# A change to a kernel

A Trainium2 kernel in Tile. Each change is traced through the code before it is run; then its result is given, and at the end why.

## The inputs

From the reference program:

~~~python
kernel_name = 'mk_adj_resnorm_d4_adj_64_5ca39a'
~~~

The reference program's inputs, by name, type and shape:

~~~text
x: float32 [8, 2048, 64]
adj: float32 [2048, 2048]
L0_gnn_embedding: float32 [2048, 16]
L0_gnn_weight: float32 [16, 3, 64, 64]
L0_gnn_bias: float32 [16, 64]
L1_gnn_H: float32 [2048, 64]
L1_gnn_W: float32 [64, 64]
L1_gnn_W_ind: float32 [64, 64]
L1_gnn_a_node: float32 [64]
L1_gnn_a_gn: float32 [64]
L1_gnn_a_ge: float32 [64]
L1_gnn_fcW: float32 [64, 128]
L1_gnn_fcb: float32 [128]
L1_gnn_av: float32 [128]
L2_gnn_weight_self: float32 [64, 64]
L2_gnn_weight_neighbor: float32 [64, 64]
L2_gnn_bias: float32 [64]
L3_gnn_W: float32 [64, 64]
~~~

## The kernel

This version passes the check below. Parts that the changes do not touch are left out, as marked.

~~~python
from contextlib import ExitStack, contextmanager
import concourse.bass as bass
from concourse import mybir
import concourse.tile as tile
from concourse.masks import make_identity
from concourse._compat import with_exitstack
F32 = mybir.dt.float32
F32R = mybir.dt.float32r
AF = mybir.ActivationFunctionType
ALU = mybir.AluOpType
AX = mybir.AxisListType
PSUM = bass.MemoryType.PSUM
DRAM = bass.MemoryType.DRAM
B, N, C, E, D, K, J = 8, 2048, 64, 64, 16, 3, 128
P = 128
NT = N // P
NQ, QW = 4, 512
NP = B // 2
BC = B * C
# ... lines 20 to 25 left out
    def __init__(self, tiles, per=1):
        self.tiles, self.per = tiles, per
# ... lines 28 to 33 left out
def r_(ap):
    return ap.bitcast(F32R)
@with_exitstack
def kernel_body(
# ... lines 38 to 41 left out
    at: bass.AP,
# ... lines 43 to 61 left out
):
    nc = tc.nc
    const = ctx.enter_context(tc.tile_pool(name="const", bufs=1))
    ident = const.tile([P, P], F32, tag="ident", name="ident")
    make_identity(nc, ident)
    ones = const.tile([P, P], F32, tag="ones", name="ones")
    nc.vector.memset(ones, 1.0)
# ... lines 69 to 72 left out
    cols_of = {
        k: const.tile([P, NT], F32, tag=k, name=k)
        for k in ("s1", "s2", "sdeg", "dinv", "dinv2", "sdinv")
# ... lines 76 to 86 left out
    def layernorm(ln, r, dst, name, swap=False, mhalf=None):
# ... lines 88 to 94 left out
        nc.scalar.activation(sq, r, AF.Square, scale=C ** -0.5)
# ... lines 96 to 98 left out
        if mhalf is not None:
# ... lines 100 to 116 left out
    def transpose(dst, src):
        nc.tensor.matmul(dst, src, ident, start=True, stop=True, is_transpose=True)
# ... lines 119 to 128 left out
    def poly_sum(ps_p, srcs, w_sb, emb_sb, j, ncols, r3):
        for bq in range(2):
            for dq in range(4):
                pp = ps_p.tile([P, 2, 2, 4 * C], F32, tag="pp", name=f"pp_{j}_{bq}_{dq}")
                for pl in range(2):
                    for k, src in enumerate(srcs):
                        for h in range(2):
                            rs = slice(h * 64, (h + 1) * 64)
# ... lines 137 to 152 left out
    def program_order():
        traced = nc.cur_bb.bb.instructions
        before = traced[-1]
        yield
        start = next(k for k in reversed(range(len(traced))) if traced[k] is before) + 1
        last = {}
        for ins in traced[start:]:
            if ins.engine in (
                mybir.EngineType.PE, mybir.EngineType.DVE, mybir.EngineType.Activation,
                mybir.EngineType.Pool,
            ):
                if ins.engine in last:
                    tc.add_manual_dep(
                        ins, last[ins.engine].name,
                        mybir.DependencyInfo(
                            mybir.DependencyClass.NoSync, mybir.DependencyReason.DATA
                        ),
                        reason="program_order",
                    )
                last[ins.engine] = ins
# ... lines 173 to 181 left out
    def lists_flag(box, tot, pm, w, an, avc):
# ... lines 183 to 185 left out
        part = box[:, NT:2 * NT + E + 3]
        nc.vector.memset(part, 0.0)
        nc.vector.tensor_scalar(part[:, 0:NT], cnt, -3.0, 0.0, op0=ALU.add, op1=ALU.max)
        yield
        nc.vector.tensor_reduce(
            part[:, NT:NT + E], pm.rearrange("p t e -> p e t"), AX.X, ALU.add
# ... lines 192 to 194 left out
        nc.vector.tensor_reduce(part[:, NT + E:NT + E + 1], cnt, AX.X, ALU.add)
        nc.vector.scalar_tensor_tensor(
            part[:, NT + E + 1:NT + E + 2], avc, -1.0, avc, op0=ALU.mult, op1=ALU.max
        )
        yield
        sq = part[0:C, NT + E + 2:NT + E + 3]
# ... lines 201 to 206 left out
        nc.tensor.matmul(tot, ones, part, start=True, stop=True)
        good = box[:, 172:172 + NT + E + 3]
        for lo, hi, bound, op in (
            (0, NT, 128.5, ALU.is_lt),
            (NT, NT + E, 0.5, ALU.is_gt),
            (NT + E, NT + E + 1, 0.5, ALU.is_lt),
            (NT + E + 1, NT + E + 2, 40.0, ALU.is_lt),
            (NT + E + 2, NT + E + 3, 25.0, ALU.is_lt),
        ):
            nc.vector.tensor_scalar(good[:, lo:hi], tot[:, lo:hi], bound, None, op0=op)
        yield
        nc.vector.tensor_reduce(fine, good, AX.X, ALU.min)
    scr = ctx.enter_context(tc.tile_pool(name="scr", bufs=1, space=DRAM))
    masks = [scr.tile([P, NT, P], F32, tag=f"m{j}", name=f"mask_{j}") for j in range(NT)]
    kept = [scr.tile([P, BC], F32, tag=f"k{j}", name=f"kept_{j}") for j in range(NT)]
    s_row = scr.tile([1, N], F32, tag="s_row", name="s_row")
    lists = {
        k: [scr.tile(shape, F32, tag=f"{k}{q}", name=f"{k}_{q}") for q in range(NQ)]
        for k, shape in (
            ("oh01", [P, QW]), ("oh23", [P, QW]), ("S", [P, 4, P]), ("pT", [E, QW])
        )
    }
    kept_i = [
        [scr.tile([P, BC], F32, tag=f"i{j}_{k}", name=f"kept_i_{j}_{k}") for k in range(2)]
        for j in range(NT - 3)
    ]
    def memberships(pre, ps, pm, fcw_sb, fcb_sb, fcg_sb):
        nc.sync.dma_start(pm, hyp.rearrange("(t p) e -> p t e", p=P))
        order01 = pre.tile([P, 1], F32, tag="order01", name="order01")
        nc.vector.memset(order01[0:64], 1.0)
        nc.vector.memset(order01[64:128], 2.0)
        tri = pre.tile([E, 2, E], F32, tag="tri", name="tri")
        for h in range(2):
            nc.gpsimd.affine_select(
                out=r_(tri[:, h, :]), in_=ones[0:E, 0:E], compare_op=ALU.is_ge, fill=0.0,
                base=0, pattern=[[1, E]], channel_multiplier=-1,
            )
        ltri = pre.tile([P, P], F32, tag="ltri", name="ltri")
        nc.gpsimd.affine_select(
            out=ltri, in_=ones, compare_op=ALU.is_gt, fill=0.0, base=0,
            pattern=[[1, P]], channel_multiplier=-1,
        )
        iota = pre.tile([P, 2, P], F32, tag="iota", name="iota")
        nc.gpsimd.iota(
            iota[:, 0, :], pattern=[[1, P]], base=0, channel_multiplier=0,
            allow_small_or_imprecise_dtypes=True,
        )
        nc.gpsimd.tensor_scalar(iota[:, 1, :], iota[:, 0, :], 4.0, None, op0=ALU.add)
        cnt3, base3, end3 = (
            pre.tile([P, NT], F32, tag=k, name=k) for k in ("cnt3", "base3", "end3")
        )
        yield
        nc.vector.tensor_scalar(pm, pm, 0.0, None, op0=ALU.is_gt)
        yield
        nc.vector.tensor_reduce(cnt3, pm, AX.X, ALU.add)
        nc.vector.tensor_scalar(cnt3, cnt3, -3.0, 0.0, op0=ALU.add, op1=ALU.max)
        yield
        pb = ps.tile([P, QW], F32, tag="sp", name="pb")
        nc.tensor.matmul(pb[:, 0:NT], ltri, cnt3, start=True, stop=True)
        nc.tensor.matmul(
            pb[:, NT:NT + 1], fcw_sb[0:C], ones[0:C, 0:1], start=True, stop=True
        )
        yield
        nc.vector.tensor_copy(base3, pb[:, 0:NT])
        nc.vector.tensor_tensor(end3, base3, cnt3, ALU.add)
        nc.vector.tensor_tensor(fcg_sb, fcb_sb, pb[:, NT:NT + 1], ALU.subtract)
        for q in range(NQ):
            raw = pre.tile([P, QW], F32, tag="pT_raw", name=f"pT_raw_{q}")
            for h in range(2):
                nc.sync.dma_start(raw[h * 64:(h + 1) * 64], hypt[:, q * QW:(q + 1) * QW])
            pT = pre.tile([P, QW], F32, tag="pT", name=f"pT_{q}")
            nc.vector.tensor_scalar(r_(pT), raw, 0.0, None, op0=ALU.is_gt)
            nc.sync.dma_start(lists["pT"][q], pT[0:E])
            yield
            pf = ps.tile([P, QW], F32, tag="sp", name=f"pf_{q}")
            nc.tensor.matmul(
                pf, r_(tri.rearrange("p h e -> p (h e)")), r_(pT[0:E]), start=True, stop=True
            )
            yield
            pfm = raw
            nc.vector.tensor_tensor(pfm, pf, pT, ALU.mult)
            oh01 = pre.tile([P, QW], F32, tag="oh01", name=f"oh01_{q}")
            nc.vector.tensor_scalar(r_(oh01), pfm, order01, None, op0=ALU.is_equal)
            nc.sync.dma_start(lists["oh01"][q], oh01)
            oh23 = pre.tile([P, QW], F32, tag="oh23", name=f"oh23_{q}")
            nc.vector.tensor_scalar(r_(oh23[0:64]), pfm[0:64], 3.0, None, op0=ALU.is_equal)
            S = pre.tile([P, 4, P], F32, tag="S", name=f"S_{q}")
            yield
            for t in range(4):
                j = 4 * q + t
                cols = slice(t * P, (t + 1) * P)
                sm = ps.tile([P, QW], F32, tag="sp", name=f"sm_{j}")
                nc.tensor.matmul(
                    sm[:, 0:E], r_(pT[0:E, cols]), r_(tri[:, 0, :]), start=True, stop=True
                )
                nc.vector.tensor_scalar(
                    r_(S[:, t, :]), iota[:, 0, :], base3[:, j:j + 1], None, op0=ALU.is_ge
                )
                nc.vector.scalar_tensor_tensor(
                    r_(S[:, t, :]), iota[:, 0, :], end3[:, j:j + 1], S[:, t, :],
                    op0=ALU.is_lt, op1=ALU.mult,
                )
                yield
                rk = pre.tile([P, 2, E], F32, tag="rk", name=f"rk_{j}")
                for h in range(2):
                    nc.vector.scalar_tensor_tensor(
                        r_(rk[:, h, :]), sm[:, 0:E], base3[:, j:j + 1], pm[:, j, :],
                        op0=ALU.add, op1=ALU.mult,
                    )
                yield
                nc.tensor.matmul(
                    sm[:, P:2 * P], r_(rk.rearrange("p h e -> p (h e)")), r_(S[:, t, :]),
                    start=True, stop=True,
                )
                yield
                nc.vector.tensor_tensor(
                    r_(oh23[64:128, cols]), sm[64:128, P:2 * P], iota[64:128, 1, :], ALU.is_equal
                )
            nc.sync.dma_start(lists["oh23"][q], oh23)
            nc.sync.dma_start(lists["S"][q], S)
            yield
    def first_product(own, pre, rawp, mskp, y_hi, y_lo, prepare):
        sb = pre.tile([P, N], F32, tag="sb", name="sb")
        x_hi, x_lo = buffer(own, 0, "x_hi"), buffer(own, 1, "x_lo")
        with tc.tile_pool(name="acc0", bufs=7, space=PSUM) as ps_acc, tc.tile_pool(
            name="sm0", bufs=1, space=PSUM
        ) as ps_s:
            def split_x(g, h):
                raw = rawp.tile([P, 2, QW], F32, tag="raw", name=f"xraw_{g}_{h}")
                lo = g * QW + h * 2 * P
                nc.sync.dma_start(
                    raw, xn[lo:lo + 2 * P, :].rearrange("(t p) c -> p t c", p=P)
                )
                for t in range(2):
                    j = 4 * g + 2 * h + t
                    nc.scalar.copy(r_(x_hi[:, j, :]), raw[:, t, :])
                    nc.vector.tensor_tensor(
# ... lines 344 to 391 stand in the diff
                            nc.tensor.matmul(
                                sp[:, jj:jj + 1], sb[0:1, j * P:(j + 1) * P], ones[0:1, 0:1],
# ... lines 394 to 409 stand in the diff
    def layer1(
        stack, own, wts, fcw_sb, fcb_sb, av_sb, fcg_sb, vecs, pm, es, hgr, aggp, agg_st, h_sb,
        i_hi, i_lo, mask_tile, times_mask,
    ):
        l1 = stack.enter_context(tc.tile_pool(name="fl1", bufs=1))
        minus1 = l1.tile([P, 1], F32, tag="minus1", name="minus1")
        nc.vector.memset(minus1, -1.0)
        mhalf = l1.tile([P, B], F32, tag="mhalf", name="mhalf")
        nc.vector.memset(mhalf, -0.5)
        oh01 = l1.tile([P, N], F32, tag="oh01", name="oh01")
        oh23 = l1.tile([P, N], F32, tag="oh23", name="oh23")
        S = l1.tile([P, NT, P], F32, tag="S", name="S")
        agg_hi, agg_lo = (
            l1.tile([P, BC], F32, tag=f"agg{i}", name=f"agg_{i}") for i in range(2)
        )
        ext = l1.tile([P, 2, 2, B], F32, tag="ext", name="ext")
        with tc.tile_pool(name="fa", bufs=2) as fa:
            pT = fa.tile([E, N], F32, tag="pT", name="pT", bufs=1)
            for q in range(NQ):
                cols = slice(q * QW, (q + 1) * QW)
                nc.sync.dma_start(pT[:, cols], lists["pT"][q])
                nc.sync.dma_start(oh01[:, cols], lists["oh01"][q])
                nc.sync.dma_start(S[:, 4 * q:4 * q + 4, :], lists["S"][q])
                nc.sync.dma_start(oh23[:, cols], lists["oh23"][q])
            stage1 = ExitStack()
            ps_tr, ps_mm = (
                stage1.enter_context(tc.tile_pool(name=n, bufs=k, space=PSUM))
                for n, k in (("ftr", 1), ("fmm", 1))
            )
            with program_order():
                md = fa.tile([P, NT, 2, E], F32, tag="md", name="md", bufs=1)
                for q in range(NQ):
                    t = slice(4 * q, 4 * q + 4)
                    nc.gpsimd.tensor_copy(
                        md[:, t], pm[:, t].unsqueeze(2).to_broadcast([P, 4, 2, E])
                    )
                denp = ps_tr.tile([P, B], F32, tag="den", name="denp")
                for j in range(NT):
                    nc.tensor.matmul(
                        denp, md[:, j].rearrange("p h e -> p (h e)"), es[:, j, :],
                        start=j == 0, stop=j == NT - 1,
                    )
                rden = fa.tile([P, B], F32, tag="rden", name="rdene", bufs=1)
                nc.vector.tensor_scalar(rden, denp, TINY, None, op0=ALU.max)
                nc.vector.reciprocal(rden, rden)
                agg = fa.tile([P, BC], F32, tag="hs", name="agg", bufs=3)
                nc.vector.tensor_tensor(b_view(agg), b_view(aggp), bcast(rden), ALU.mult)
                he = fa.tile([P, BC], F32, tag="xT", name="he")
                nc.scalar.activation(he, agg, AF.Exp)
                nagg_hi, nagg_lo = (
                    own.tile([P, BC], F32, tag=f"b0_{k}", name=f"nagg_{k}") for k in (11, 15)
                )
                def halves(hi, lo, f, c):
                    s = slice(0 if c else 64, P)
                    nc.vector.tensor_scalar(r_(hi[s]), agg[s], f, c, op0=ALU.mult, op1=ALU.add)
                    full = fa.tile([P, BC], F32, tag="full", name="full", bufs=1)
                    nc.vector.tensor_scalar(full[s], agg[s], f, c, op0=ALU.mult, op1=ALU.add)
                    nc.vector.tensor_tensor(r_(lo[s]), full[s], hi[s], ALU.subtract)
# ... lines 468 to 476 left out
                for h in range(2):
                    rs = slice(h * 64, (h + 1) * 64)
                    nc.tensor.matmul(fc[:, h, :], fcw_sb[rs], heT[rs], start=True, stop=True)
                th = fa.tile([P, 2, QW], F32, tag="the", name="the", bufs=1)
# ... lines 481 to 486 left out
                sp = ps_tr.tile([P, QW], F32, tag="sm", name="sep")
                for b in range(B):
                    nc.tensor.matmul(
                        sp[:, b:b + 1], th[:, b % 2, (b // 2) * P:(b // 2 + 1) * P], av_sb,
# ... lines 491 to 493 left out
                nc.vector.tensor_scalar(ese, sp[:, 0:B], TOP, None, op0=ALU.min)
# ... lines 495 to 497 left out
                nc.vector.tensor_copy(r_(ese2[:, 0, :]), ese)
                nc.vector.tensor_tensor(r_(ese2[:, 1, :]), ese, ese2[:, 0, :], ALU.subtract)
                dn = ps_tr.tile([P, NT, 2, B], F32, tag="tr", name="dnp")
                for j in range(NT):
                    nc.tensor.matmul(
                        dn[:, j].rearrange("p k b -> p (k b)"), r_(pT[0:E, j * P:(j + 1) * P]),
                        r_(ese2[0:E].rearrange("p k b -> p (k b)")), start=True, stop=True,
                    )
                for h in range(2):
                    s = slice(h * 64, (h + 1) * 64)
# ... lines 508 to 530 left out
        ps_g = stack.enter_context(tc.tile_pool(name="fg", bufs=1, space=PSUM))
        ps_m = stack.enter_context(tc.tile_pool(name="fm", bufs=2, space=PSUM))
        ps_s = stack.enter_context(tc.tile_pool(name="fs", bufs=1, space=PSUM))
        ps_acc = stack.enter_context(tc.tile_pool(name="fi", bufs=1, space=PSUM))
        ps_fc = stack.enter_context(tc.tile_pool(name="ff", bufs=1, space=PSUM))
        extv = ext.rearrange("p u k b -> p (u k b)")
        def units(j, dst):
            cols = slice(j * P, (j + 1) * P)
            sm = ps_s.tile([P, QW], F32, tag="sm", name=f"sx_{j}")
            for i in range(2):
                nc.tensor.matmul(
                    sm[:, P + 32 * i:P + 32 * i + 32], (oh01, oh23)[i][:, cols], extv,
                    start=True, stop=True,
                )
            nc.tensor.matmul(
                sm[:, P + 64:P + 80], S[:, j, :], hgr[:, j].rearrange("p k b -> p (k b)"),
                start=True, stop=True,
            )
            transpose(sm[:, 0:P], S[:, j, :])
            yield "sx"
            ST = small("ST", f"ST_{j}", (P, P), 3)
            nc.scalar.copy(ST, sm[:, 0:P])
            ex = small("ex", f"ex_{j}", (P, 5, 2, B))
            nc.scalar.copy(ex.rearrange("p u k b -> p (u k b)"), sm[:, P:P + 80])
# ... lines 555 to 565 left out
            nc.scalar.activation(tau, gate, AF.Tanh, scale=0.5)
            tau3 = small("tau3", f"tau3_{j}")
            nc.scalar.activation(tau3, tau[:, 3, :], AF.Copy, bias=1.0)
# ... lines 569 to 577 left out
            for i in range(2):
                gp = ps_g.tile([P, 2, BC], F32, tag="g", name=f"gp_{j}_{i}")
                for u in range(2):
                    rs = slice(u * 64, (u + 1) * 64)
                    for part in (agg_hi, agg_lo):
                        nc.tensor.matmul(
                            gp[:, u, :], r_((oh01, oh23)[i][rs, cols]), r_(part[rs]),
                            start=part is agg_hi, stop=part is agg_lo,
# ... lines 586 to 592 left out
                nc.vector.scalar_tensor_tensor(
                    d[:, 0:n], h_sb[:, j, :].unsqueeze(1).to_broadcast([P, n, BC]), 1.0,
                    gp[:, 0:n], op0=ALU.add, op1=ALU.subtract,
# ... lines 596 to 604 left out
                if i == 0:
                    dp = ps_m.tile([P, BC], F32, tag="m", name=f"dp_{j}")
                    nc.tensor.matmul(dp, S[:, j, :], h_sb[:, j, :], start=True, stop=False)
                    for part in (nagg_hi, nagg_lo):
                        nc.tensor.matmul(
                            dp, r_(oh23[64:128, cols]), r_(part[64:128]),
                            start=False, stop=part is nagg_lo,
                        )
                    yield "dp"
                    for b in range(B):
                        bc = slice(b * C, (b + 1) * C)
                        nc.scalar.activation(
                            d2[:, 1, bc], dp[:, bc], AF.Copy, scale=tau3[:, b:b + 1]
# ... lines 618 to 636 left out
        def industry(j):
            a = mask_tile(mjp, j, "l1")
            acc = ps_acc.tile([P, BC], F32, tag="acc", name=f"ind_{j}")
            for mt in range(NT):
                times_mask(acc, a, i_hi, i_lo, mt)
                if mt % 2 == 1:
                    yield "i"
            sdeg = cols_of["sdeg"][:, j:j + 1]
            ind = row("ind", f"ind_{j}")
            nc.scalar.activation(ind, acc, AF.Copy, scale=sdeg)
# ... lines 647 to 649 left out
            nc.vector.scalar_tensor_tensor(
                dlt, acc, sdeg, g_of[j], op0=ALU.mult, op1=ALU.subtract
# ... lines 652 to 654 left out
        def mix_and_norm(j):
# ... lines 656 to 663 left out
            for i, src in enumerate((g, ind)):
                mv = ps_m.tile([P, BC], F32, tag="m", name=f"trm_{j}_{i}")
                for pr in range(NP):
                    pc = slice(pr * P, (pr + 1) * P)
# ... lines 668 to 676 left out
                for h in range(2):
                    rs = slice(h * 64, (h + 1) * 64)
# ... lines 679 to 683 left out
            nc.vector.tensor_tensor(th, fc, th, ALU.subtract)
            yield "sub"
            df = ps_s.tile([P, QW], F32, tag="sm", name=f"df_{j}")[:, 0:B]
# ... lines 687 to 693 left out
            nc.scalar.activation(sw, df, AF.Tanh, scale=0.5)
# ... lines 695 to 709 left out
            nc.scalar.activation(sq, r, AF.Square, scale=C ** -0.5)
# ... lines 711 to 718 left out
            for b in range(B):
                bc = slice(b * C, (b + 1) * C)
                nc.scalar.activation(x2[:, j, bc], r[:, bc], AF.Copy, scale=rstd[:, b:b + 1])
# ... lines 722 to 734 left out
        def run(who, j, whats):
            for what in whats.split():
                if 0 <= j < NT:
                    got = next(who[j])
                    assert got == what, (j, got, what)
        with program_order():
# ... lines 741 to 751 left out
    def layer0(
        own, l0s, rawp, mskp, ps_acc, ps_tr, ps_p, w_sb, emb_sb, bias_sb, bad, deg, y_hi, y_lo,
        layer1s,
    ):
# ... lines 756 to 761 left out
        def tile(tag, name, shape=(P, BC), bufs=2):
            if tag not in homes:
                return l0s.tile(list(shape), F32, tag=tag, name=name, bufs=bufs)
            turn[tag] = turn.get(tag, -1) + 1
            home = homes[tag][turn[tag] % len(homes[tag])]
            return own.tile(list(shape), F32, tag=f"b0_{home}", name=name)
        def load_adj(j):
            raws[j] = []
            for h in range(2):
                raw = rawp.tile([P, 8, P], F32, tag="raw", name=f"adj_{j}_{h}")
                for k in range(2):
                    nc.sync.dma_start(
                        raw[:, 4 * k:4 * k + 4, :],
                        at[j // 4, 2 * h + k][:, :, (j % 4) * P:(j % 4 + 1) * P],
                    )
                raws[j].append(raw)
            srow[j] = tile("srow", f"srow_{j}", (P, P), 3)
            nc.sync.dma_start(srow[j], s_row[0, j * P:(j + 1) * P].partition_broadcast(P))
        def load_x(j):
            ncols = slice(j * P, (j + 1) * P)
# ... lines 782 to 788 left out
        def mask(j, h):
            m = mskp.tile([P, 8, P], F32, tag="m", name=f"msk_{j}_{h}")
            nc.vector.tensor_scalar(r_(m), raws[j][h], 0.0, None, op0=ALU.is_gt)
# ... lines 792 to 812 left out
        def first_terms(j):
            y1 = tile("y1", f"y1_{j}")
            nc.gpsimd.tensor_tensor(y1, y_hi[:, j, :], y_lo[:, j, :], ALU.add)
# ... lines 816 to 835 left out
        def product(j):
            acc = ps_acc.tile([P, BC], F32, tag="acc", name=f"y2p_{j}")
            for mt in range(NT):
                for part in (y_hi, y_lo):
                    nc.tensor.matmul(
                        acc, r_(msk[j, mt // 8][:, mt % 8, :]), r_(part[:, mt, :]),
                        start=mt == 0 and part is y_hi, stop=mt == NT - 1 and part is y_lo,
                    )
                if mt == NT - 1:
                    y2 = tile("y2", f"y2_{j}")
                    nc.scalar.activation(y2, acc, AF.Copy, scale=cols_of["s2"][:, j:j + 1])
                    terms[j]["y2n"] = y2
                yield
        def second_term(j):
# ... lines 850 to 854 left out
            nc.vector.tensor_tensor(y2T, tr, terms[j]["x"], ALU.subtract)
            terms[j]["y2"] = y2T
        def degrees(j):
            dp = ps_tr.tile([P, QW], F32, tag="tr", name=f"dgp_{j}")
            nc.tensor.matmul(
                dp[:, 0:1], msk[j, 1, "s"][1][:, 0], ones[:, 0:1], start=True, stop=True
            )
            nc.scalar.copy(deg[:, j:j + 1], dp[:, 0:1])
        def weigh(j, g):
# ... lines 864 to 866 left out
            for pl in range(2):
                for k, name in enumerate(("x", "y1", "y2")):
                    for h in range(2):
                        rs = slice(h * 64, (h + 1) * 64)
# ... lines 871 to 884 left out
        def normed(j, step):
            r = resid[j]
            if step == 0:
# ... lines 888 to 893 left out
                nc.scalar.activation(sq, r, AF.Square, scale=C ** -0.5)
# ... lines 895 to 921 left out
        def scores(j):
            sp = ps_tr.tile([P, NP, 2, 2], F32, tag="tr", name=f"sgp_{j}")
            for pr in range(NP):
                nc.tensor.matmul(
                    sp[:, pr].rearrange("p i h -> p (i h)"), xTs[j][:, pr, :],
# ... lines 927 to 929 left out
            nc.scalar.copy(sg, sp[:, :, 0, :])
            nc.scalar.copy(hgr[:, j, 0, :].rearrange("p (r h) -> p r h", h=2), sp[:, :, 1, :])
# ... lines 932 to 937 left out
        def project(j):
            mm = ps_p.tile([P, 2, 2, 4 * C], F32, tag="pp", name=f"hp_{j}")
            mm = mm.rearrange("p h l (m x) -> p h (l m) x", m=2)
            for pr in range(NP):
                for h in range(2):
                    rs = slice(h * 64, (h + 1) * 64)
# ... lines 944 to 952 left out
            if stay:
                hi, lo = y_hi[:, j, :], y_lo[:, j, :]
# ... lines 955 to 957 left out
            nc.scalar.copy(r_(by_half(hi)), mm[:, :, :, C:2 * C])
            nc.vector.tensor_tensor(
                r_(by_half(lo)), mm[:, :, :, C:2 * C], by_half(hi), ALU.subtract
# ... lines 961 to 985 left out
        with program_order():
# ... lines 987 to 989 left out
            for _ in product(0):
                pass
            second_term(0)
            for j in range(NT + 1):
# ... lines 994 to 997 left out
                for g in range(8):
# ... lines 999 to 1013 left out
                    elif g == 3:
                        if j + 1 < NT:
                            for _ in product(j + 1):
                                pass
# ... lines 1018 to 1020 left out
                        if j == NT - 2:
                            for t in range(len(kept_i)):
                                for y, kept_part in zip((y_hi, y_lo), kept_i[t]):
# ... lines 1024 to 1026 left out
                    elif g == 5:
                        when(j + 1, compare, 1)
                        if j:
                            next(flags, None)
# ... lines 1031 to 1038 left out
    def short_program(top):
# ... lines 1040 to 1053 left out
        def load_weights():
            for h in range(2):
                s = slice(h * 64, (h + 1) * 64)
                nc.sync.dma_start(wb[s, 0:C], w1)
                nc.sync.dma_start(wb[s, C:2 * C], w1i)
            for i, v in enumerate((a_node, a_gn, a_ge)):
# ... lines 1060 to 1067 left out
            for h in range(2):
                s = slice(h * 64, (h + 1) * 64)
# ... lines 1070 to 1072 left out
        def prepare(ps, pre):
# ... lines 1074 to 1076 left out
            yield from memberships(pre, ps, pm, fcw_sb, fcb_sb, fcg_sb)
        big = top.enter_context(tc.tile_pool(name="big", bufs=1))
        y_hi, y_lo = buffer(big, 0, "y_hi"), buffer(big, 1, "y_lo")
# ... lines 1080 to 1083 left out
        def times_mask(acc, a, hi, lo, mt):
            for part in (hi, lo):
                nc.tensor.matmul(
                    acc, r_(a[:, mt, :]), r_(part[:, mt, :]),
                    start=mt == 0 and part is hi, stop=mt == NT - 1 and part is lo,
# ... lines 1089 to 1091 left out
        own = top.enter_context(tc.tile_pool(name="own", bufs=1))
        agg_st = ExitStack()
        with tc.tile_pool(name="l0", bufs=1) as l0, tc.tile_pool(
            name="raw", bufs=4
        ) as rawp, tc.tile_pool(name="msk", bufs=4) as mskp:
            bad = l0.tile([P, 2 * NT], F32, tag="bad", name="bad")
            deg = l0.tile([P, NT], F32, tag="deg", name="deg")
            with tc.tile_pool(name="pre", bufs=1) as pre:
                first_product(
                    own, pre, rawp, mskp, y_hi, y_lo, lambda ps: prepare(ps, pre)
# ... lines 1102 to 1105 left out
            aggp = agg_st.enter_context(tc.tile_pool(name="fag", bufs=1, space=PSUM)).tile(
                [P, BC], F32, tag="agg", name="aggp"
            )
            with tc.tile_pool(name="l0s", bufs=2) as l0s, tc.tile_pool(
                name="accs0", bufs=1, space=PSUM
            ) as ps_acc, tc.tile_pool(name="trs0", bufs=2, space=PSUM) as ps_tr, tc.tile_pool(
                name="pps0", bufs=2, space=PSUM
            ) as ps_p:
                layer0(
                    own, l0s, rawp, mskp, ps_acc, ps_tr, ps_p, w_sb, emb_sb, bias_sb, bad, deg,
                    y_hi, y_lo, (h_sb, wb, wa, vecs, av_sb, pm, es, hgr, aggp),
                )
                s1, dinv = cols_of["s1"], cols_of["dinv"]
                nc.vector.tensor_tensor(deg, deg, s1, ALU.mult)
                nc.vector.tensor_scalar(deg, deg, 0.0, None, op0=ALU.max)
                nc.scalar.activation(dinv, deg, AF.Sqrt, bias=ones[:, 0:1])
                nc.vector.reciprocal(dinv, dinv)
                nc.vector.tensor_tensor(cols_of["dinv2"], dinv, dinv, ALU.mult)
                nc.vector.tensor_tensor(cols_of["sdinv"], s1, dinv, ALU.mult)
                nc.vector.tensor_scalar(deg, deg, 1.0, None, op0=ALU.max)
                nc.vector.reciprocal(deg, deg)
                nc.vector.tensor_tensor(cols_of["sdeg"], s1, deg, ALU.mult)
                nc.vector.tensor_reduce(bad[:, 0:1], bad, AX.X, ALU.add)
                sp = ps_tr.tile([P, QW], F32, tag="tr", name="badp")
                nc.tensor.matmul(sp[:, 0:1], ones, bad[:, 0:1], start=True, stop=True)
                nc.vector.tensor_scalar(bad[:, 0:1], sp[:, 0:1], 0.5, None, op0=ALU.is_lt)
                nc.vector.tensor_tensor(bad[:, 0:1], bad[:, 0:1], fine, ALU.mult)
                nc.vector.tensor_scalar(flag, bad[:, 0:1], -1.0, 1.0, op0=ALU.mult, op1=ALU.add)
        x2 = layer1(
            own, wts, fcw_sb, fcb_sb, av_sb, fcg_sb, vecs, pm, es, hgr, aggp, agg_st, h_sb, y_hi,
            y_lo, mask_tile, times_mask,
        )
        with tc.tile_pool(name="l2", bufs=2) as l2p, tc.tile_pool(
            name="mj2", bufs=3
        ) as mjp, tc.tile_pool(name="ylo", bufs=1) as ylop, tc.tile_pool(
            name="acc2", bufs=2, space=PSUM
        ) as ps_acc, tc.tile_pool(name="tr2", bufs=2, space=PSUM) as ps_tr, tc.tile_pool(
            name="mm2", bufs=2, space=PSUM
        ) as ps_mm:
# ... lines 1145 to 1152 left out
            u_hi, u_lo = y_hi, y_lo
            for j in range(NT):
                xT = x_transposed(x2, j, f"l2_{j}")
                for p2 in range(2):
# ... lines 1157 to 1161 left out
                    cs = slice(p2 * 256, (p2 + 1) * 256)
                    def pair(t):
                        return t[:, j, cs].rearrange("p (i c) -> p i c", i=2)
                    nc.scalar.copy(r_(pair(u_hi)), mm[:, :, 1, :])
                    nc.vector.tensor_tensor(
                        r_(pair(u_lo)), mm[:, :, 1, :], pair(u_hi), ALU.subtract
# ... lines 1168 to 1178 left out
            def projected(j):
# ... lines 1180 to 1185 left out
                di = cols_of["dinv"][:, j:j + 1]
                nc.scalar.activation(r_(v_hi[:, j, :]), mm, AF.Copy, scale=di)
                nc.vector.scalar_tensor_tensor(
                    r_(v_lo[:, j, :]), mm, di, v_hi[:, j, :], op0=ALU.mult, op1=ALU.subtract
                )
                nc.vector.scalar_tensor_tensor(
                    x2[:, j, :], mm, cols_of["dinv2"][:, j:j + 1], x2[:, j, :],
                    op0=ALU.mult, op1=ALU.add,
                )
            for j in range(NT):
                a = mask_tile(mjp, j, "l2")
                acc = ps_acc.tile([P, BC], F32, tag="acc", name=f"a2_{j}")
                for mt in range(NT):
                    times_mask(acc, a, u_hi, u_lo, mt)
                r = l2p.tile([P, BC], F32, tag="r", name=f"r2_{j}")
                nc.vector.scalar_tensor_tensor(
                    r, acc, cols_of["s1"][:, j:j + 1], x2[:, j, :], op0=ALU.mult, op1=ALU.add
# ... lines 1203 to 1207 left out
            for j in range(NT):
                a = mask_tile(mjp, j, "l3")
                acc = ps_acc.tile([P, BC], F32, tag="acc", name=f"a3_{j}")
                for mt in range(NT):
                    times_mask(acc, a, v_hi, v_lo, mt)
                r = l2p.tile([P, BC], F32, tag="r", name=f"r3_{j}")
                nc.vector.scalar_tensor_tensor(
                    r, acc, cols_of["sdinv"][:, j:j + 1], x2[:, j, :], op0=ALU.mult, op1=ALU.add
# ... lines 1216 to 1219 left out
    def general_program(ctx):
# ... lines 1221 to 1235 left out
        def a_loader(pool):
            held = {}
            def piece(q, kk):
                if (q, kk) not in held:
                    if len(held) == AT_BUFS:
                        del held[next(iter(held))]
                    t = pool.tile([P, 4, QW], F32, tag="at", name=f"at_{q}_{kk}")
                    nc.sync.dma_start(t, at[q, kk])
                    held[q, kk] = t
                return held[q, kk]
            return piece
        def a_times(piece, q, jj, rhs, acc):
            for mt in range(NT):
                nc.tensor.matmul(
                    acc,
                    piece(q, mt // 4)[:, mt % 4, jj * P:(jj + 1) * P],
                    rhs[:, mt, :],
                    start=mt == 0,
                    stop=mt == NT - 1,
                )
        with tc.tile_pool(name="gl0", bufs=1) as l0, tc.tile_pool(
            name="gat0", bufs=AT_BUFS
        ) as at0, tc.tile_pool(name="gacc0", bufs=2, space=PSUM) as ps_acc, tc.tile_pool(
            name="gtr0", bufs=2, space=PSUM
        ) as ps_tr, tc.tile_pool(name="gpp0", bufs=2, space=PSUM) as ps_p:
# ... lines 1261 to 1263 left out
            for q in range(NQ):
                cols = slice(q * QW, (q + 1) * QW)
                for kk in range(4):
                    a = piece(q, kk)
                    for m in range(4):
                        if kk == 0 and m == 0:
# ... lines 1270 to 1272 left out
                for jj in range(4):
                    j = 4 * q + jj
                    acc = ps_acc.tile([P, BC], F32, tag="acc", name=f"y1p_{j}")
                    a_times(piece, q, jj, x_sb, acc)
                    nc.scalar.copy(y1[:, j, :], acc)
            degp = ps_tr.tile([P, QW], F32, tag="tr", name="degp")
            for j in range(NT):
                nc.tensor.matmul(
                    degp[:, j:j + 1], rows[:, j * P:(j + 1) * P], ones[:, 0:1], start=True, stop=True
                )
            nc.scalar.activation(dinv, degp[:, 0:NT], AF.Sqrt, bias=ones[:, 0:1])
            nc.vector.reciprocal(dinv, dinv)
            for q in reversed(range(NQ)):
                cols = slice(q * QW, (q + 1) * QW)
# ... lines 1287 to 1290 left out
                for pr in range(NP):
                    pc = slice(pr * P, (pr + 1) * P)
# ... lines 1293 to 1296 left out
                    acc = ps_acc.tile([P, QW], F32, tag="acc", name=f"y2p_{q}_{pr}")
                    for mt in range(NT):
                        nc.tensor.matmul(
                            acc,
                            y1[:, mt, pc],
                            piece(q, mt // 4)[:, mt % 4, :],
                            start=mt == 0,
                            stop=mt == NT - 1,
                        )
                    nc.vector.scalar_tensor_tensor(
                        y2T[:, pr, :], acc, 2.0, xT[:, pr, :], op0=ALU.mult, op1=ALU.subtract
                    )
                for jj in range(4):
                    j = 4 * q + jj
                    ncols = slice(jj * P, (jj + 1) * P)
# ... lines 1312 to 1335 left out
        def replicated(vec, name):
# ... lines 1337 to 1339 left out
            for h in range(2):
                s = slice(h * 64, (h + 1) * 64)
# ... lines 1342 to 1357 left out
        for h in range(2):
            s = slice(h * 64, (h + 1) * 64)
# ... lines 1360 to 1377 left out
        def member_cap(t):
            nc.vector.tensor_scalar(t, t, 0.0, BIG, op0=ALU.is_gt, op1=ALU.mult)
            nc.vector.tensor_scalar(t, t, NEG, None, op0=ALU.add)
        with tc.tile_pool(name="g_h", bufs=1) as hp:
# ... lines 1382 to 1388 left out
            with tc.tile_pool(name="g_l1b", bufs=1) as l1b, tc.tile_pool(
                name="g_l1s", bufs=2
            ) as l1s, tc.tile_pool(name="g_trb", bufs=2, space=PSUM) as ps_tr, tc.tile_pool(
                name="g_mmb", bufs=4, space=PSUM
            ) as ps_mm, tc.tile_pool(name="g_aggb", bufs=1, space=PSUM) as ps_agg:
# ... lines 1394 to 1397 left out
                for pr in range(NP):
                    pc = slice(pr * P, (pr + 1) * P)
                    xT = l1b.tile([P, N], F32, tag="xa", name=f"xT1_{pr}")
                    for q in range(NQ):
# ... lines 1402 to 1409 left out
                    for q in range(NQ):
                        cols = slice(q * QW, (q + 1) * QW)
# ... lines 1412 to 1427 left out
                    for q in range(NQ):
                        cols = slice(q * QW, (q + 1) * QW)
# ... lines 1430 to 1443 left out
                    for q in range(NQ):
# ... lines 1445 to 1454 left out
                    for h in range(2):
                        s = slice(h * 64, (h + 1) * 64)
# ... lines 1457 to 1471 left out
                    for q in range(NQ):
                        cols = slice(q * QW, (q + 1) * QW)
# ... lines 1474 to 1488 left out
            with tc.tile_pool(name="g_l1c", bufs=2) as l1c, tc.tile_pool(
                name="g_l1t", bufs=2
            ) as l1t, tc.tile_pool(name="g_l1z", bufs=2) as l1z, tc.tile_pool(
                name="g_trc", bufs=2, space=PSUM
            ) as ps_tr, tc.tile_pool(name="g_hb", bufs=2, space=PSUM) as ps_hb, tc.tile_pool(
                name="g_gp", bufs=1, space=PSUM
            ) as ps_g:
                def coefficients(pr):
# ... lines 1497 to 1507 left out
                    nc.vector.tensor_tensor(
                        l2b, l2b, mx.unsqueeze(2).to_broadcast([P, 2 * NT, E]), ALU.subtract
# ... lines 1510 to 1518 left out
                    for q in range(NQ):
# ... lines 1520 to 1527 left out
                def interpolate(pr, half, f):
# ... lines 1529 to 1539 left out
                    for c in range(HW // QW):
                        lo = half * HW + c * QW
                        nc.vector.scalar_tensor_tensor(
                            t[:, c * QW:(c + 1) * QW], hb[:, c * QW:(c + 1) * QW], af,
                            beta[:, pr, lo:lo + QW], op0=ALU.subtract, op1=ALU.mult,
# ... lines 1545 to 1563 left out
                steps = [(pr, half, f) for pr in range(NP) for half in range(2) for f in range(C)]
                coef = {0: coefficients(0)}
                ready = interpolate(*steps[0])
                for i, (pr, half, f) in enumerate(steps):
# ... lines 1568 to 1570 left out
                    if i + 1 < len(steps):
                        ready = interpolate(*steps[i + 1])
# ... lines 1573 to 1585 left out
        with tc.tile_pool(name="g_l1e", bufs=2) as l1e, tc.tile_pool(
            name="g_acce", bufs=2, space=PSUM
        ) as ps_acc, tc.tile_pool(name="g_fce", bufs=2, space=PSUM) as ps_fc, tc.tile_pool(
            name="g_dfe", bufs=2, space=PSUM
        ) as ps_df, tc.tile_pool(name="g_tre", bufs=2, space=PSUM) as ps_tr:
            for q in range(NQ):
                cols = slice(q * QW, (q + 1) * QW)
                dg = ps_df.tile([P, QW], F32, tag="df", name=f"dg_{q}")
                nc.tensor.matmul(dg, ones, rows[:, cols], start=True, stop=True)
                rdeg = l1e.tile([P, QW], F32, tag="rdeg", name=f"rdeg_{q}", bufs=1)
                nc.vector.tensor_scalar(rdeg, dg, 1.0, None, op0=ALU.max)
                nc.vector.reciprocal(rdeg, rdeg)
                mix = l1e.tile([P, NP, QW], F32, tag="mix", name=f"mix_{q}", bufs=1)
                for pr in range(NP):
                    acc = ps_acc.tile([P, QW], F32, tag="acc", name=f"ind_{q}_{pr}")
                    for mt in range(NT):
                        nc.tensor.matmul(
                            acc,
                            hind[:, mt, pr * P:(pr + 1) * P],
                            piece(q, mt // 4)[:, mt % 4, :],
                            start=mt == 0,
                            stop=mt == NT - 1,
                        )
                    ind = l1e.tile([P, QW], F32, tag="ind", name=f"indT_{q}_{pr}")
                    nc.vector.tensor_tensor(ind, acc, rdeg, ALU.mult)
                    g = gT[:, pr, cols]
                    df = ps_df.tile([P, QW], F32, tag="df", name=f"df_{q}_{pr}")
                    for n, (h, s) in enumerate((h, s) for h in range(2) for s in range(2)):
                        rs = slice(h * 64, (h + 1) * 64)
# ... lines 1615 to 1621 left out
                    nc.vector.tensor_tensor(ind, ind, g, ALU.subtract)
# ... lines 1623 to 1643 left out
        with tc.tile_pool(name="g_l2", bufs=1) as l2p, tc.tile_pool(
            name="g_acc2", bufs=2, space=PSUM
        ) as ps_acc, tc.tile_pool(name="g_tr2", bufs=2, space=PSUM) as ps_tr, tc.tile_pool(
            name="g_mm2", bufs=4, space=PSUM
        ) as ps_mm:
# ... lines 1649 to 1656 left out
            for j in reversed(range(NT)):
                xT = x_transposed(j, f"l2_{j}")
                us = ps_mm.tile([P, BC], F32, tag="mm", name=f"us_{j}")
                nc.tensor.matmul(
                    us, ones[0:1, :], bias2_sb.to_broadcast([1, B, C]), start=True, stop=False
# ... lines 1662 to 1674 left out
            for q in reversed(range(NQ)):
                for jj in range(4):
                    j = 4 * q + jj
                    acc = ps_acc.tile([P, BC], F32, tag="acc", name=f"a2_{j}")
                    a_times(piece, q, jj, u_sb, acc)
                    r = ln([P, BC], "r", f"r2_{j}")
                    nc.vector.tensor_tensor(r, acc, x_sb[:, j, :], ALU.add)
                    layernorm(ln, r, x_sb[:, j, :], f"l2_{j}")
            y_sb = buffer(l2b, 2, "y")
            for j in range(NT):
# ... lines 1685 to 1691 left out
                nc.scalar.activation(y_sb[:, j, :], yp, AF.Copy, scale=di)
# ... lines 1693 to 1695 left out
            for q in range(NQ):
                for jj in range(4):
                    j = 4 * q + jj
                    acc = ps_acc.tile([P, BC], F32, tag="acc", name=f"a3_{j}")
                    a_times(piece, q, jj, y_sb, acc)
                    r = ln([P, BC], "r", f"r3_{j}")
                    nc.vector.scalar_tensor_tensor(
                        r, acc, dinv[:, j:j + 1], x_sb[:, j, :], op0=ALU.mult, op1=ALU.add
# ... lines 1704 to 1709 left out
    needed = nc.values_load(
        flag[0:1, 0:1], min_val=0, max_val=1,
        skip_runtime_bounds_check_because="written as 0 or 1 above",
    )
# ... lines 1714 to 1716 left out
def kernel(**inputs):
# ... lines 1718 to 1723 left out
    laid = {
        "xn": x.transpose(1, 0, 2).reshape(N, BC),
        "xt": x.reshape(NP, 2, N, C).transpose(1, 3, 0, 2).reshape(P, NP, N),
        "at": adj.T.reshape(4, 4, P, NQ, QW).transpose(3, 0, 2, 1, 4),
# ... lines 1728 to 1758 left out
~~~

## The check

Each version is built for the chip and then run in the instruction-level simulator with its race detector on. The run must end, and the outputs must be finite and agree with the reference within bounds. A version can fail by a data race, a semaphore race, a deadlock, NaN or inf, wrong values, a read of memory that it has not written, or a refusal by the build. The simulator fills memory that was never written with NaN and refuses most reads of bytes that still belong to an earlier tile. Tile gives a tile its slot at its first write; tiles of one tag take their slots in the order in which the code first writes them, while other ready work may be reordered; a deadlock over slots is found when the kernel is built.

## Change 1, to the kernel above

~~~diff
--- before.py
+++ after.py
@@ -344,48 +344,65 @@
                         r_(x_lo[:, j, :]), raw[:, t, :], x_hi[:, j, :], ALU.subtract
                     )
             steps = prepare(ps_s)
-            for q in range(NQ):
-                qc = slice(q * QW, (q + 1) * QW)
-                accs = [
-                    ps_acc.tile([P, BC], F32, tag="acc", name=f"y1p_{4 * q + jj}")
-                    for jj in range(4)
-                ]
-                kks = [q] + [kk for kk in range(4) if kk != q]
-                dg = pre.tile([P, 4, P], F32, tag="dg", name=f"dg_{q}")
-                for i, kk in enumerate(kks):
-                    for h in range(2):
-                        raw = rawp.tile([P, 2, QW], F32, tag="raw", name=f"raw_{q}_{kk}_{h}")
-                        nc.sync.dma_start(raw, at[q, kk][:, 2 * h:2 * h + 2, :])
-                        if q == 0:
-                            split_x(kk, h)
-                        m = mskp.tile([P, 2, QW], F32, tag="m", name=f"m_{q}_{kk}_{h}")
-                        nc.vector.tensor_scalar(r_(m), raw, 0.0, None, op0=ALU.is_gt)
-                        if i == 0:
-                            for t in range(2):
-                                jj = 2 * h + t
-                                nc.vector.tensor_tensor(
-                                    dg[:, jj, :], raw[:, t, jj * P:(jj + 1) * P], ident, ALU.mult
+            pieces = [
+                (q, i, kk, h)
+                for q in range(NQ)
+                for i, kk in enumerate([q] + [kk for kk in range(4) if kk != q])
+                for h in range(2)
+            ]
+            m_of, dgs, accs = {}, {}, {}
+            def begin(n):
+                if n >= len(pieces):
+                    return
+                q, i, kk, h = pieces[n]
+                raw = rawp.tile([P, 2, QW], F32, tag="raw", name=f"raw_{q}_{kk}_{h}")
+                nc.sync.dma_start(raw, at[q, kk][:, 2 * h:2 * h + 2, :])
+                m = mskp.tile([P, 2, QW], F32, tag="m", name=f"m_{q}_{kk}_{h}")
+                nc.vector.tensor_scalar(r_(m), raw, 0.0, None, op0=ALU.is_gt)
+                m_of[n] = m
+                if q == 0:
+                    split_x(kk, h)
+                if i == 0:
+                    if h == 0:
+                        dgs[q] = pre.tile([P, 4, P], F32, tag="dg", name=f"dg_{q}")
+                    for t in range(2):
+                        jj = 2 * h + t
+                        nc.vector.tensor_tensor(
+                            dgs[q][:, jj, :], raw[:, t, jj * P:(jj + 1) * P], ident, ALU.mult
+                        )
+            with program_order():
+                begin(0)
+                begin(1)
+                for n, (q, i, kk, h) in enumerate(pieces):
+                    begin(n + 2)
+                    qc = slice(q * QW, (q + 1) * QW)
+                    if i + h == 0:
+                        accs[q] = [
+                            ps_acc.tile([P, BC], F32, tag="acc", name=f"y1p_{4 * q + jj}")
+                            for jj in range(4)
+                        ]
+                    m = m_of.pop(n)
+                    for t in range(2):
+                        mt = 4 * kk + 2 * h + t
+                        for jj in range(4):
+                            for part in (x_hi, x_lo):
+                                nc.tensor.matmul(
+                                    accs[q][jj],
+                                    r_(m[:, t, jj * P:(jj + 1) * P]),
+                                    r_(part[:, mt, :]),
+                                    start=i + h + t == 0 and part is x_hi,
+                                    stop=i == 3 and h + t == 2 and part is x_lo,
                                 )
-                        for t in range(2):
-                            mt = 4 * kk + 2 * h + t
-                            for jj in range(4):
-                                for part in (x_hi, x_lo):
-                                    nc.tensor.matmul(
-                                        accs[jj],
-                                        r_(m[:, t, jj * P:(jj + 1) * P]),
-                                        r_(part[:, mt, :]),
-                                        start=i + h + t == 0 and part is x_hi,
-                                        stop=i == 3 and h + t == 2 and part is x_lo,
-                                    )
-                        if q and (q, i) > (1, 0):
-                            for _ in range(4):
+                        if n > 9 and i:
+                            for _ in range(1 + t):
                                 next(steps, None)
-                    if i == 0:
+                    if (i, h) == (0, 1):
                         sp = ps_s.tile([P, QW], F32, tag="sp", name=f"sp_{q}")
                         nc.tensor.matmul(
-                            sp, ones, dg.rearrange("p j n -> p (j n)"), start=True, stop=True
+                            sp, ones, dgs[q].rearrange("p j n -> p (j n)"), start=True, stop=True
                         )
                         nc.scalar.copy(sb[:, qc], sp)
+                    if (i, h) == (1, 0):
                         sp = ps_s.tile([P, QW], F32, tag="sp", name=f"sc_{q}")
                         for jj in range(4):
                             j = 4 * q + jj
@@ -394,16 +411,16 @@
                                 start=True, stop=True,
                             )
                         nc.vector.tensor_copy(cols_of["s1"][:, 4 * q:4 * q + 4], sp[:, 0:4])
-                for jj in range(4):
-                    j = 4 * q + jj
-                    s = cols_of["s1"][:, j:j + 1]
-                    nc.scalar.activation(r_(y_hi[:, j, :]), accs[jj], AF.Copy, scale=s)
-                    nc.vector.scalar_tensor_tensor(
-                        r_(y_lo[:, j, :]), accs[jj], s, y_hi[:, j, :],
-                        op0=ALU.mult, op1=ALU.subtract,
-                    )
-            for _ in steps:
-                pass
+                    if (i, h) == (3, 1):
+                        for jj in range(4):
+                            j = 4 * q + jj
+                            s = cols_of["s1"][:, j:j + 1]
+                            nc.scalar.activation(r_(y_hi[:, j, :]), accs[q][jj], AF.Copy, scale=s)
+                            nc.vector.scalar_tensor_tensor(
+                                r_(y_lo[:, j, :]), accs[q][jj], s, y_hi[:, j, :],
+                                op0=ALU.mult, op1=ALU.subtract,
+                            )
+                assert next(steps, None) is None
             nc.sync.dma_start(s_row, sb[0:1, :])
             nc.vector.tensor_scalar(cols_of["s2"], cols_of["s1"], 2.0, None, op0=ALU.mult)
     @with_exitstack
~~~

### Trace

1. The diff, in order.
 - The nested `q`/`kk`/`h` loops become a flat list `pieces` of 4·4·2 = 32 entries, with n = 8q + 2i + h.
 - `begin(n)` issues the load (`raw`, 4 slots), the mask (`m`, 4 slots), `split_x` (`xraw`, tag `raw`) and the diagonal product (`dg`, 1 slot). It runs two pieces ahead.
 - The whole loop now sits inside `with program_order():`.
 - `accs[q]` (tag `acc`, 7 PSUM slots) is made when i + h == 0.
 - `next(steps, None)` moves inside the `t` loop, under `if n > 9 and i:`, with `1 + t` calls.
 - `sp_q` (tag `sp`, 1 PSUM slot) moves to (i, h) == (0, 1), and `sc_q` (same tag and slot) to (1, 0).
 - The evacuation to `y_hi`/`y_lo` moves to (3, 1).
 - The drain `for _ in steps: pass` becomes `assert next(steps, None) is None`.

2. Masks. At piece n, `begin(n + 2)` writes m_{n+2}, so m_n, m_{n+1} and m_{n+2} are live out of 4 slots. At n = 2, m_4 takes the slot of m_0, whose matmuls are traced at n = 0. At n = 30 and 31, `if n >= len(pieces): return` ends the prefetch. Does Vector order ever put a mask before something it needs? The slot of m_{n+2} needs the matmuls of n-2 only, which are earlier on TensorE. This closes.

3. `raw`. For q == 0 each `begin` takes two slots, raw and xraw, and all their readers (mask, `dg` product, `scalar.copy`, subtract) are traced inside the same `begin`. The slots are released in code order. The x halves needed by piece n are written in `begin(n)`, because in q = 0 kk runs 0..3 with `split_x(kk, h)`. This closes.

4. `dg`. dg_1 is written in `begin(8)` at n = 6, and dg_0 was read by the `sp_0` matmul at n = 1. The second half of dg_0 is written in `begin(1)`, before that read. This closes.

5. `acc`. The q = 0 group takes slots 1 to 4. The q = 1 group takes the three free ones plus one released by the q = 0 evacuation, traced at n = 7 on ScalarE and VectorE before n = 8. The evacuation reads `s1` columns 4q..4q+3, written at n = 8q + 2 from `sb`, which was copied at n = 8q + 1. `start` is true only at i + h + t == 0, and `stop` at i == 3, h = 1, t = 1. Each accumulator is a separate tile, so none shares a bank with another open group; the Trainium skill (PSUM) says a second `first_mm` in a shared bank would clear the first group's bits, and that does not arise. This closes.

6. How many calls does the generator get? `n > 9 and i` holds for n = 10..15, 18..23 and 26..31, which is 18 pieces. Each gives 1 + 2 = 3 calls, so 54, and the assert makes a 55th.

7. How many yields does `memberships` have? Four come before its `q` loop: after `end3` is made, after the `is_gt` on `pm`, after `cnt3`, and after the `pb` matmuls. Per q there is one after the `pT` DMA (pos 1), one after `pf` (2), one after `S` (3), three for each of four t (4 to 15), and one after the DMAs (16). The total is 4 + 4·16 = 68. Lines 1074-1076 of `prepare`, ahead of `yield from`, are left out and can only add yields.

8. Does the assert catch the shortfall? A bare `yield` hands out None, so `next(steps, None) is None` is true whether or not the generator is finished. With 55 calls and no hidden yields, it stops at 4 + 48 + 3: q = 3, just before `for t in range(4)`. Then `nc.sync.dma_start(lists["oh23"][q], oh23)` and `nc.sync.dma_start(lists["S"][q], S)` are never issued for q = 3. `layer1` later issues `nc.sync.dma_start(S[:, 4 * q:4 * q + 4, :], lists["S"][q])` for every q. That is a read of a DRAM tile nobody wrote. The old code made 4 calls on each of 22 halves, 88, and then drained, so it finished.

9. Does the single `sp` slot survive the interleaving under the new ordering edges? `program_order` links each TensorE, VectorE, ScalarE and Pool instruction to the previous traced one on its engine. Formerly no such edge existed here, so ready work could pass a matmul waiting for its slot. The generator position at each main-loop use of `sp` from `sp_1` on, taken with no hidden yields, is:
 - `sp_1` at n = 9: 0 calls, nothing live.
 - `sc_1` at n = 10: 3 calls, after `cnt3`, before `pb`; nothing live.
 - `sp_2` at n = 17: 18 calls (n = 10..15; n = 16 and 17 have i == 0).
 - `sc_2` at n = 18: 21 calls, 4 + 16 + 1, nothing live.
 - `sp_3` at n = 25: 36 calls, 4 + 32, nothing live.
 - `sc_3` at n = 26: 39 calls, position 3 of q = 2; `pf` has been read, nothing live.

10. `sp_2` in detail. 18 calls are 4 + 14. Position 14 of q = 0 is the second yield of t = 3: the `sm_3` matmul into `sm[:, 0:E]` and both `rk` products are traced. The second matmul, `sm[:, P:2 * P], r_(rk...)`, is not, nor is the compare reading `sm[64:128, P:2 * P]`. At n = 17 the loop traces `sp = ps_s.tile([P, QW], F32, tag="sp", name=f"sp_{q}")` and its matmul on TensorE. The next generator call comes at n = 18, after the t = 0 matmuls, and traces the second `sm_3` matmul on TensorE.

11. The wait cycle. The `sp_2` matmul needs the one `sp` slot, hence the release of `sm_3`. The release depends on every accessor of `sm_3`, including its second matmul. That matmul is later in the TensorE chain and cannot go before the `sp_2` matmul. Could the scheduler lift it ahead? The manual edge from `program_order` forbids that. Could another slot serve? `tc.tile_pool(name="sm0", bufs=1, space=PSUM)` gives one, and `acc` takes the other 7 of the 8 banks. The cycle has no exit.

12. Does the unseen prefix of `prepare` change step 10? One hidden yield puts `sp_2` at position 13, after the first `sm_3` matmul, with the second still pending: the same cycle. With two, `sp_2` falls at position 12, where only the Vector compare of `sm_2` is pending, and passes. But `sc_2` then falls at position 15, and its `tensor_copy` into `s1` precedes the Vector compare of `sm_3`. That copy needs the `sc_2` matmul, which needs the `sm_3` release: a cycle again. The printed lines therefore give a cycle for zero, one or two.

13. Ranking. The slot cycle at `sp_2` holds on every schedule and is found while slots are assigned, in the first product. The missing `S` and `oh23` writes of step 8 would be met later, when `layer1` reads the lists, unless the builder rejects an unwritten tile while tracing. The forecast is a deadlock over the single `sp` slot, with the unwritten lists as the second fault.

Verdict before the run: it deadlocks (chance of passing: 3 in 100).

### Result

The version deadlocked.

~~~text
DeadlockException: Deadlock detected!
Tile y1_0_1365 (needed by I-1366, InstTensorTensor from kernel.py::832) is waiting for a slot of tag 'b0_5' of pool 'own' (bufs=1); all of that tag's slots are held by x_hi_5_226.
Tile pT_raw_2_1070 (needed by I-1071, InstDMACopy from kernel.py::276) is waiting for a slot of tag 'pT_raw' of pool 'pre' (bufs=1); all of that tag's slots are held by pT_raw_1_839.
Tile sp_2_812 (needed by I-813, InstMatmult from kernel.py::401) is waiting for a slot of tag 'sp' of pool 'sm0' (bufs=1); all of that tag's slots are held by sm_3_753.
Tile raw_3_3_1_974 (needed by I-975, InstDMACopy from kernel.py::359) is waiting for a slot of tag 'raw' of pool 'raw' (bufs=4); all of that tag's slots are held by raw_2_1_1_851, raw_2_3_0_884, raw_2_3_1_913, raw_3_3_0_942.
Tile xT_0_1333 (needed by I-1334, InstDMACopy from kernel.py::800) is waiting for a slot of tag 'b0_0' of pool 'own' (bufs=1); all of that tag's slots are held by x_hi_0_221.
Tile xs_0_1337 (needed by I-1338, InstDMACopy from kernel.py::804) is waiting for a slot of tag 'b0_3' of pool 'own' (bufs=1); all of that tag's slots are held by x_hi_3_224.
Tile xT_1_1347 (needed by I-1348, InstDMACopy from kernel.py::800) is waiting for a slot of tag 'b0_1' of pool 'own' (bufs=1); all of that tag's slots are held by x_hi_1_222.
Tile xs_1_1351 (needed by I-1352, InstDMACopy from kernel.py::804) is waiting for a slot of tag 'b0_4' of pool 'own' (bufs=1); all of that tag's slots are held by x_hi_4_225.
Tile xT_2_1436 (needed by I-1437, InstDMACopy from kernel.py::800) is waiting for a slot of tag 'b0_2' of pool 'own' (bufs=1); all of that tag's slots are held by x_hi_2_223.
If the tiles on a line above must be live at the same time, raise bufs= for their tag or give some of them another tag.
  line 1772, in kernel: with tile.TileContext(nc) as tc:
~~~

## Trying a fix

Step 11 found this fault: `sp_2_812` waits for tag 'sp' of `sm0`, held by `sm_3_753`, whose second matmul `program_order` keeps later. A separate main-loop slot, paid for from `acc`, fits any hidden prefix. Step 8's unfinished generator, passed by the vacuous assert, also needs a real drain.

~~~diff
--- before.py
+++ after.py
@@ -329,5 +329,5 @@
         sb = pre.tile([P, N], F32, tag="sb", name="sb")
         x_hi, x_lo = buffer(own, 0, "x_hi"), buffer(own, 1, "x_lo")
-        with tc.tile_pool(name="acc0", bufs=7, space=PSUM) as ps_acc, tc.tile_pool(
+        with tc.tile_pool(name="acc0", bufs=6, space=PSUM) as ps_acc, tc.tile_pool(
             name="sm0", bufs=1, space=PSUM
         ) as ps_s:
@@ -398,5 +398,5 @@
                                 next(steps, None)
                     if (i, h) == (0, 1):
-                        sp = ps_s.tile([P, QW], F32, tag="sp", name=f"sp_{q}")
+                        sp = ps_s.tile([P, QW], F32, tag="sc", name=f"sp_{q}")
                         nc.tensor.matmul(
                             sp, ones, dgs[q].rearrange("p j n -> p (j n)"), start=True, stop=True
@@ -404,5 +404,5 @@
                         nc.scalar.copy(sb[:, qc], sp)
                     if (i, h) == (1, 0):
-                        sp = ps_s.tile([P, QW], F32, tag="sp", name=f"sc_{q}")
+                        sp = ps_s.tile([P, QW], F32, tag="sc", name=f"sc_{q}")
                         for jj in range(4):
                             j = 4 * q + jj
@@ -421,5 +421,6 @@
                                 op0=ALU.mult, op1=ALU.subtract,
                             )
-                assert next(steps, None) is None
+                for _ in steps:
+                    pass
             nc.sync.dma_start(s_row, sb[0:1, :])
             nc.vector.tensor_scalar(cols_of["s2"], cols_of["s1"], 2.0, None, op0=ALU.mult)
~~~

Each tag now has one traced sequence: `pb`, `pf`, `sm` on 'sp', and `sp_q`, `sc_q` on 'sc', every release traced before the next first write. PSUM stays at 6 + 1 + 1 = 8 banks. With six `acc` slots, two of each new group wait for an evacuation already traced. The drain writes the last `oh23` and `S`. The remaining risk is a later fault in left-out lines, which weighs little. Chance of passing: 90 in 100.

The patched version passed the check.

The run confirms that separate slots remove the deadlock; the patched version was not run on a chip. The patch cures the fault. It gives up one `acc` slot, so less of the next group can overlap an evacuation. The drain was not tested alone, and "any hidden prefix" rests on left-out lines. Aligning the generator's calls could keep seven slots, but would depend on those lines.

## Why change 1 failed

The deciding rule is that a slot is released only after all accessors of its tile, while `program_order()` keeps TensorE work in traced order; it comes from the code and the message. Before the change the main loop and the generator shared the tag too, but no `program_order()` stood here, so the generator's pending work could go ahead of main-loop work that waited for the slot. By the printed lines, with no hidden yield, that pending work was a VectorE compare: `sp_2` then came after 32 calls, with only the compare of `sm_6` still untraced.

On a chip. The build stops while the instructions are being ordered, so no program exists and nothing reaches a chip.

On a chip. The build stops while the instructions are being ordered, so no program exists and nothing reaches a chip.

The trace in hindsight. The forecast was right. Steps 10 and 11 decided it, and the message names the same tile pair. Step 12 rested on left-out lines of `prepare`; the message narrows that doubt, since two hidden yields would have stopped at `sc_2` instead. The second fault, step 8's 55 calls against at least 68 yields, was not reached by the failing run. The patched version keeps the 54 calls of the loop and finishes the rest with `for _ in steps: pass`.

To carry over. When an interleaved generator shares a tag with its host loop and per-engine program order is then imposed, count the generator's position at each first write to a tile of that tag. Check that the tile whose slot is needed has no later access that program order, on the same engine or through another, puts behind that first write. Count its calls against its yields too, since an assert on `next(...)` returning None cannot tell a bare yield from the end.
